# Rework of the FFN's tail: who rounds tile 11, when tile 10 is finished, and how the split last tile is transposed and projected down

A Trainium2 kernel in raw Bass, reviewed for correctness before it was run.

## The reference

~~~python
import numpy as np
import jax
import jax.numpy as jnp
def _softmax(x, axis=-1):
    return jax.nn.softmax(x, axis=axis)
def _gelu(x):
    return jax.nn.gelu(x, approximate=True)
def _silu(x):
    return jax.nn.silu(x)
def _sigmoid(x):
    return jax.nn.sigmoid(x)
def _layernorm(x, axis=-1, eps=1e-05):
    m = jnp.mean(x, axis=axis, keepdims=True)
    v = jnp.var(x, axis=axis, keepdims=True)
    return (x - m) / jnp.sqrt(v + eps)
def _scatter_add(tgt, idx, src, axis=0):
    return tgt.at[idx].add(src)
def _segment_sum(src, seg, n):
    return jax.ops.segment_sum(src, seg, n)
kernel_name = 'mk_flamingo_gated_d1_seqx_r4_f62d6f'
def setup_inputs(seed: int=0):
    np.random.seed(seed)
    _w = jnp.asarray
    def _rec_inputs():
        import jax
        import jax.numpy as jnp
        _rk = jax.random.key(seed)
        x = 7.22e-05 + 1 * jax.random.normal(jax.random.fold_in(_rk, 1), (16, 100, 512), jnp.float32)
        _lenS = 100 - jax.random.randint(jax.random.fold_in(_rk, 7), (16,), 0, max(1, 100 // 4) + 1, jnp.int32)
        _lenS2 = 361 - jax.random.randint(jax.random.fold_in(_rk, 8), (16,), 0, max(1, 361 // 4) + 1, jnp.int32)
        _ctx_2048P = jax.random.normal(jax.random.fold_in(_rk, 11), (16, 16, 512), jnp.float32)
        _ctx_2048c = jax.random.dirichlet(jax.random.fold_in(_rk, 511), 0.3 * jnp.ones((16,), jnp.float32), (16, 361))
        _ctx_2048t = jnp.einsum('bsk,bkd->bsd', _ctx_2048c, _ctx_2048P)
        _ctx_2048t = _ctx_2048t * jax.lax.rsqrt(jnp.mean(jnp.square(_ctx_2048t)) + 1e-12) * 0.953939
        ctx_2048 = 4.13588e-05 + 0.999923 * (_ctx_2048t + 0.3 * jax.random.normal(jax.random.fold_in(_rk, 611), (16, 361, 512), jnp.float32))
        _validS = jnp.arange(100)[None, :] < _lenS[:, None]
        _validS2 = jnp.arange(361)[None, :] < _lenS2[:, None]
        _causal = jnp.tril(jnp.ones((100, 100), dtype=bool))
        mask_BxS2_bf1 = jnp.ones((16, 361), dtype=bool)
        _g = jax.random.normal(jax.random.fold_in(_rk, 9001), (2, 1), jnp.float32)
        _g = jnp.sign(_g) * jnp.maximum(jnp.abs(_g), 1.0) + (_g == 0) * 1.0
        g_xattn = _g[0]
        g_ffn = _g[1]
        return (x, ctx_2048, mask_BxS2_bf1, g_xattn, g_ffn)
    x, ctx_2048, mask_BxS2_bf1, g_xattn, g_ffn = _rec_inputs()
    def _L0_xattn_setup():
        import jax, jax.numpy as jnp
        import numpy as np
        import math
        D_MODEL = 512
        N_Q_HEADS = 16
        N_KV_HEADS = 4
        HEAD_DIM = D_MODEL // N_Q_HEADS
        B = 4
        S = 256
        def _alibi_slopes(num_heads):
            n = 2 ** int(math.floor(math.log2(num_heads)))
            m0 = 2.0 ** (-8.0 / n)
            return m0 ** jnp.arange(1, n + 1, dtype=jnp.float32)
        key = jax.random.key(seed)
        ks = jax.random.split(key, 8)
        xavier = lambda k, fi, fo: jax.random.normal(k, (fi, fo), jnp.float32) * math.sqrt(2.0 / (fi + fo))
        return {'query': jax.random.normal(ks[0], (B, S, D_MODEL), jnp.float32), 'key': jax.random.normal(ks[1], (B, S, D_MODEL), jnp.float32), 'value': jax.random.normal(ks[2], (B, S, D_MODEL), jnp.float32), 'mask': jnp.ones((B, S), dtype=bool), 'Wq': xavier(ks[3], D_MODEL, N_Q_HEADS * HEAD_DIM), 'Wk': xavier(ks[4], D_MODEL, N_KV_HEADS * HEAD_DIM), 'Wv': xavier(ks[5], D_MODEL, N_KV_HEADS * HEAD_DIM), 'Wo': xavier(ks[6], D_MODEL, D_MODEL)}
    _L0_xattn_all = _L0_xattn_setup()
    _L0_xattn_in = {k: v for k, v in _L0_xattn_all.items() if k in ('Wq', 'Wk', 'Wv', 'Wo')}
    del _L0_xattn_all
    def _L0_ffn_setup():
        import jax, jax.numpy as jnp
        import numpy as np
        EPS = 1e-05
        RMS_EPS = 1e-06
        def activation_quant(x, num_bits=8):
            qn = -2 ** (num_bits - 1)
            qp = 2 ** (num_bits - 1) - 1
            xf = x.astype(jnp.float32)
            s = qp / jnp.clip(jnp.max(jnp.abs(xf), axis=-1, keepdims=True), EPS, None)
            return (jnp.clip(jnp.round(xf * s), qn, qp) / s).astype(x.dtype)
        def weight_quant(w):
            wf = w.astype(jnp.float32)
            s = 1.0 / jnp.clip(jnp.mean(jnp.abs(wf)), EPS, None)
            return (jnp.clip(jnp.round(wf * s), -1.0, 1.0) / s).astype(w.dtype)
        def bit_linear(x, w):
            qx = x + jax.lax.stop_gradient(activation_quant(x) - x)
            qw = w + jax.lax.stop_gradient(weight_quant(w) - w)
            return jnp.einsum('bsh,oh->bso', qx, qw)
        def rms_norm(x, weight, eps=RMS_EPS):
            xf = x.astype(jnp.float32)
            var = jnp.mean(xf * xf, axis=-1, keepdims=True)
            return weight * (xf * jax.lax.rsqrt(var + eps)).astype(x.dtype)
        key = jax.random.key(seed)
        k1, k2, k3, k4 = jax.random.split(key, 4)
        B, S, H, I = (2, 512, 512, 2048)
        scale = 1.0 / np.sqrt(H)
        return {'x': jax.random.normal(k1, (B, S, H), dtype=jnp.float32), 'w_gate': jax.random.normal(k2, (I, H), dtype=jnp.float32) * scale, 'w_up': jax.random.normal(k3, (I, H), dtype=jnp.float32) * scale, 'w_down': jax.random.normal(k4, (H, I), dtype=jnp.float32) * (1.0 / np.sqrt(I)), 'ln_weight': jnp.ones((I,), dtype=jnp.float32)}
    _L0_ffn_all = _L0_ffn_setup()
    _L0_ffn_in = {k: v for k, v in _L0_ffn_all.items() if k in ('w_gate', 'w_up', 'w_down', 'ln_weight')}
    del _L0_ffn_all
    return {'x': x, 'ctx_2048': ctx_2048, 'mask_BxS2_bf1': mask_BxS2_bf1, 'g_xattn': g_xattn, 'g_ffn': g_ffn, 'L0_xattn_Wq': _L0_xattn_in['Wq'], 'L0_xattn_Wk': _L0_xattn_in['Wk'], 'L0_xattn_Wv': _L0_xattn_in['Wv'], 'L0_xattn_Wo': _L0_xattn_in['Wo'], 'L0_ffn_w_gate': _L0_ffn_in['w_gate'], 'L0_ffn_w_up': _L0_ffn_in['w_up'], 'L0_ffn_w_down': _L0_ffn_in['w_down'], 'L0_ffn_ln_weight': _L0_ffn_in['ln_weight']}
def reference(x, ctx_2048, mask_BxS2_bf1, g_xattn, g_ffn, L0_xattn_Wq, L0_xattn_Wk, L0_xattn_Wv, L0_xattn_Wo, L0_ffn_w_gate, L0_ffn_w_up, L0_ffn_w_down, L0_ffn_ln_weight):
    import jax
    import jax.numpy as jnp
    def _L0_xattn_ref(query, key, value, mask, Wq, Wk, Wv, Wo):
        import jax, jax.numpy as jnp
        import numpy as np
        import math
        D_MODEL = 512
        N_Q_HEADS = 16
        N_KV_HEADS = 4
        HEAD_DIM = D_MODEL // N_Q_HEADS
        B = 4
        S = 256
        def _alibi_slopes(num_heads):
            n = 2 ** int(math.floor(math.log2(num_heads)))
            m0 = 2.0 ** (-8.0 / n)
            return m0 ** jnp.arange(1, n + 1, dtype=jnp.float32)
        b, q_len, d = query.shape
        kv_len = key.shape[1]
        G = N_KV_HEADS
        Hpg = N_Q_HEADS // G
        dh = HEAD_DIM
        Q = (query @ Wq).reshape(b, q_len, G, Hpg, dh)
        K = (key @ Wk).reshape(b, kv_len, G, dh)
        V = (value @ Wv).reshape(b, kv_len, G, dh)
        Q = Q / math.sqrt(dh)
        scores = jnp.einsum('bqghd,bkgd->bghqk', Q, K)
        rel = jnp.arange(kv_len, dtype=jnp.float32)[None, :] - jnp.arange(q_len, dtype=jnp.float32)[:, None]
        m = _alibi_slopes(N_Q_HEADS).reshape(1, G, Hpg, 1, 1)
        scores = scores + m * rel[None, None, None]
        neg = jnp.finfo(scores.dtype).min
        scores = jnp.where(mask[:, None, None, None, :], scores, neg)
        w = jax.nn.softmax(scores, axis=-1)
        out = jnp.einsum('bghqk,bkgd->bqghd', w, V)
        out = out.reshape(b, q_len, G * Hpg * dh)
        return out @ Wo
    def _L0_ffn_ref(x, w_gate, w_up, w_down, ln_weight):
        import jax, jax.numpy as jnp
        import numpy as np
        EPS = 1e-05
        RMS_EPS = 1e-06
        def activation_quant(x, num_bits=8):
            qn = -2 ** (num_bits - 1)
            qp = 2 ** (num_bits - 1) - 1
            xf = x.astype(jnp.float32)
            s = qp / jnp.clip(jnp.max(jnp.abs(xf), axis=-1, keepdims=True), EPS, None)
            return (jnp.clip(jnp.round(xf * s), qn, qp) / s).astype(x.dtype)
        def weight_quant(w):
            wf = w.astype(jnp.float32)
            s = 1.0 / jnp.clip(jnp.mean(jnp.abs(wf)), EPS, None)
            return (jnp.clip(jnp.round(wf * s), -1.0, 1.0) / s).astype(w.dtype)
        def bit_linear(x, w):
            qx = x + jax.lax.stop_gradient(activation_quant(x) - x)
            qw = w + jax.lax.stop_gradient(weight_quant(w) - w)
            return jnp.einsum('bsh,oh->bso', qx, qw)
        def rms_norm(x, weight, eps=RMS_EPS):
            xf = x.astype(jnp.float32)
            var = jnp.mean(xf * xf, axis=-1, keepdims=True)
            return weight * (xf * jax.lax.rsqrt(var + eps)).astype(x.dtype)
        h = jax.nn.silu(bit_linear(x, w_gate)) * bit_linear(x, w_up)
        h = rms_norm(h, ln_weight)
        return bit_linear(h, w_down)
    x = x + jnp.tanh(g_xattn[0]) * _L0_xattn_ref(_layernorm(x, axis=-1), ctx_2048, ctx_2048, mask_BxS2_bf1, L0_xattn_Wq, L0_xattn_Wk, L0_xattn_Wv, L0_xattn_Wo)
    x = x + jnp.tanh(g_ffn[0]) * _L0_ffn_ref(_layernorm(x, axis=-1), L0_ffn_w_gate, L0_ffn_w_up, L0_ffn_w_down, L0_ffn_ln_weight)
    return x
_drawn_inputs = setup_inputs
def setup_inputs(seed=0):
    import zlib
    import numpy as np
    out = dict(_drawn_inputs(seed))
    spreads = {'L0_ffn_ln_weight': (1.0, 0.2)}
    factors = {}
    for name, (base, spread) in spreads.items():
        noise = np.random.default_rng([zlib.crc32(name.encode()), seed]).standard_normal(out[name].shape)
        drawn = base * np.exp(spread * noise) if base else spread * noise
        out[name] = jnp.asarray(drawn.astype(out[name].dtype))
    for name, factor in factors.items():
        out[name] = (out[name] * factor).astype(out[name].dtype)
    return out
~~~

## The kernel before

This version passed the check below.

Parts that the change does not touch are left out, as marked.

~~~python
from contextlib import ExitStack
import concourse.bass as bass
from concourse import mybir
F32 = mybir.dt.float32
F32R = mybir.dt.float32r
BF16 = mybir.dt.bfloat16
U8 = mybir.dt.uint8
U16 = mybir.dt.uint16
ALU = mybir.AluOpType
ACT = mybir.ActivationFunctionType
AX_X = mybir.AxisListType.X
P = 128
B, SQ, D = 16, 100, 512
SK = 361
SKP = SK + 1
CT_BUFS = 3
G, HPG, DH = 4, 4, 32
H = G * HPG
HQ = HPG * SQ
C = D // P
CTW = C * SK + 1
F = 2048
FC = F // P
NJ = F // 512
T = B * SQ
NT, TAIL = T // P, T % P
KT = 121
KT_AT = [0, 120, 240]
KT_USED = [120, 120, 121]
UNITS = len(KT_AT) * G
PAIRS = H // 2
ROWS_S = 3 * DH + 5
ROWS = ROWS_S + 2
XG = 4
WCH = 3 * C
QCH = 1024
QN = WCH * F // QCH
MASKED = float(2 ** 100)
ROUND = float(1.5 * 2 ** 23)
MIDDLE = 2 ** 14
LN_EPS, Q_EPS, RMS_EPS = 1e-5, 1e-5, 1e-6
ABS_EARLY = 5
ABS_AT = {2: 5, 4: 6, 6: 7, 8: 8, 10: 9, 12: 10, 14: 11}
SCORES_AT = {8 + i: (i // 4, 2 * (i % 4)) for i in range(8)}
QK_STEPS = {5: 0, 9: 1, 13: 2}
SLOTS = 4
LATE_SLOT = 3
STORED_K = 2 * SKP * 4
QUANT_BYTES = QCH * 2
NORMALISE_BEHIND = {3: (0, 1), 5: (2,)}
O_TILES = (2, 3, 4, B)
BEHIND = {0: [("t", 2, 4)],
# ... lines 53 to 59 left out
def flamingo_block(nc, x, ctx_t, mask, gates, wq, wk, wv, wo, w_ffn, ln_w, alibi_q, alibi_k, eye, out):
# ... lines 61 to 178 left out
    q_scratch = nc.dram_tensor("q_scratch", [B, 2, P, HQ], F32, kind="Internal").ap()
    m_scratch = nc.dram_tensor("m_scratch", [B, SK], F32, kind="Internal").ap()
# ... lines 181 to 183 left out
    with ctx:
        def psum(name, shape):
            return ctx.enter_context(nc.psum_tensor(name, shape, F32))
        def sem(name):
            return ctx.enter_context(nc.semaphore(name))
# ... lines 189 to 220 left out
        cth_ready, ctl_ready = sem("cth_ready"), sem("ctl_ready")
        k_done, v_done, v_ready = sem("k_done"), sem("v_done"), sem("v_ready")
        kh_ready, kl_ready = sem("kh_ready"), sem("kl_ready")
        qk_in = [sem(f"qk_in{i}") for i in range(SLOTS)]
        s_done, s_maxed = sem("s_done"), sem("s_maxed")
        nm_split, nm_turned, nm_ready, nm_in = sem("nm_split"), sem("nm_turned"), sem("nm_ready"), sem("nm_in")
        st_done, exp_done = sem("st_done"), sem("exp_done")
        pv_done, o_ready = sem("pv_done"), sem("o_ready")
        log_ready, inv_ready, newton_step = sem("log_ready"), sem("inv_ready"), sem("newton_step")
        o_copied = sem("o_copied")
        lnw_in = sem("lnw_in")
        halves_in = sem("halves_in")
        half_sums, halves_swapped = sem("half_sums"), sem("halves_swapped")
        first_rounded, second_rounded = sem("first_rounded"), sem("second_rounded")
        halves_whole, halves_turned = sem("halves_whole"), sem("halves_turned")
        xb_in = [sem(f"xb_in{i}") for i in range(2)]
        oh_ready, ol_ready, wo_done = sem("oh_ready"), sem("ol_ready"), sem("wo_done")
        x1_ready, ln_step, f_rstd_set = sem("x1_ready"), sem("ln_step"), sem("f_rstd_set")
        xd_ready, scale_step, scales_ready, c_ready = sem("xd_ready"), sem("scale_step"), sem("scales_ready"), sem("c_ready")
        ident_set = sem("ident_set")
        xq_rounded, first_turned, first_ready = sem("xq_rounded"), sem("first_turned"), sem("first_ready")
        x_whole, xq_turned = sem("x_whole"), sem("xq_turned")
        gu_done, silu_done, h_done = sem("gu_done"), sem("silu_done"), sem("h_done")
        sq_done, z_done, zmax_done = sem("sq_done"), sem("z_done"), sem("zmax_done")
        rms_step, rms_sum_set, rms_var_set, rms_set = sem("rms_step"), sem("rms_sum_set"), sem("rms_var_set"), sem("rms_set")
        qs_ready, dq_ready = sem("qs_ready"), sem("dq_ready")
        x1_kept = sem("x1_kept")
        y_rounded = sem("y_rounded")
        y_whole = [sem(f"y_whole{n}") for n in range(2)]
        y_turned = [sem(f"y_turned{n}") for n in range(2)]
        down_done, out_ready = sem("down_done"), sem("out_ready")
# ... lines 252 to 272 left out
        def _(sp):
# ... lines 274 to 279 left out
            for dst, src in ((ident[:, :], eye), (gate_in, gates.rearrange("(a n) -> a n", a=1).broadcast_to([P, 2])),
                             (aq_f[96:101, :, :], alibi_q), (ak_f[96:103, :, :], alibi_k), (mask_u[:, :], mask)):
                sp.dma_start(dst, src).then_inc(const_in, 16)
            sp.dma_start(wq_f[:, :, :], wq).then_inc(wq_in, 16)
            load_x(1)
            for dst, src in ((wk_f, wk), (wv_f, wv)):
                for a in range(C):
                    sp.dma_start(dst[32 * a:32 * a + 32, :, :], src[:, a, :].rearrange("(i c) n -> i c n", c=C)).then_inc(wkv_in, 16)
            load_x(2)
            load_x(3)
# ... lines 290 to 350 left out
            def load_xb(t, par, rows=P):
                if not (isinstance(t, int) and t < 2):
                    sp.wait_ge(x1_ready, t - 1)
                for r in range(0, P, rows):
                    sp.dma_start(xb[par][r:r + rows, :], x_rows[bass.ds(t * P, rows)]).then_inc(xb_in[par], 16)
# ... lines 356 to 362 left out
            sp.dma_start(lnw[:, :], ln_w.rearrange("(a n) -> a n", a=1).broadcast_to([P, F])).then_inc(lnw_in, 16)
            def store_out(t, par, rows=P):
                sp.wait_ge(out_ready, t + 1)
                sp.dma_start(out_rows[bass.ds(t * P, rows)], ob[par][0:rows, :]).then_inc(out_stored[par], 16)
            def turn_y(t, rows=P):
                if not (isinstance(t, int) and t == 0):
                    sp.wait_ge(down_done, t)
                for n in range(2):
                    sp.wait_ge(y_whole[n], t + 1)
                    sp.dma_start_transpose(yq[:, 8 * n:8 * n + 8, 0:rows],
                                           y_int[0:rows, F // 2 * n:F // 2 * (n + 1)]).then_inc(y_turned[n], 16)
            def turn_xq(t, rows=P):
                sp.wait_ge(x_whole, t)
                if t >= 2:
                    sp.wait_ge(gu_done, (t - 1) * NJ)
                sp.dma_start_transpose(xq[t % 2][:, :, 0:rows], x_int[0:rows, :]).then_inc(xq_turned, 16)
            def turn_y_halves():
                sp.wait_ge(halves_whole, 2)
                sp.dma_start_transpose(yq_halves[:, :, :], y_int[:, 0:F // 2]).then_inc(halves_turned, 16)
            load_xb(2, 0)
            turn_xq(1)
            load_xb(3, 1)
            turn_y(0)
            for t in range(1, NT):
                turn_xq(t + 1)
                if t + 3 <= NT:
                    load_xb(t + 3, (t + 3) % 2, P if t + 3 < NT else TAIL)
                if t == 1:
                    sp.wait_ge(pv_done, B * 3)
                    for i in range(2):
                        sp.dma_start(lnw_halves[64 * i:64 * i + 64, :],
                                     ln_w.rearrange("(a n) -> a n", a=2)[i:i + 1].broadcast_to([64, F // 2])).then_inc(halves_in, 16)
                store_out(t - 1, (t - 1) % 2)
                turn_y(t)
            turn_y_halves()
            store_out(NT - 1, 1)
            store_out(NT, 0, TAIL)
            sp.wait_ge(out_stored[0], 16 * 7)
            sp.wait_ge(out_stored[1], 16 * 6)
        @block.gpsimd
        def _(pool):
            def passed():
                pool.sem_inc(pool_passed, 1)
            def x_rstd(s, par, turn):
                pool.wait_ge(mv_done, (s + 1) * XG)
                passed()
                nc.gpsimd.tensor_scalar(var_eps[par][0:SQ, :], mv[par][0:SQ, 1:2 * XG:2], LN_EPS, None, ALU.add).then_inc(var_set, 1)
                pool.wait_ge(var_set, s + 1)
                nc.gpsimd.tensor_tensor(rstd[par][0:SQ, :], var_eps[par][0:SQ, :],
                                        minus_half[0:SQ, :].broadcast_to([SQ, XG]), ALU.pow).then_inc(rstd_set, 1)
# ... lines 413 to 415 left out
            def late_rows():
                pool.wait_ge(kl_ready, B)
                nc.gpsimd.tensor_copy(qs_late[96:101, :, :], qs[0][96:101, :, :]).then_inc(late_set, 1)
                nc.gpsimd.tensor_copy(ks_late[96:103, :, :], ks[0][96:103, :, :]).then_inc(late_set, 1)
                pool.wait_ge(late_set, 2)
            pool.wait_ge(rstd_set, B // XG)
            pool.wait_ge(alibi_set, 6)
            pool.wait_ge(v_done, B - 2)
            def load_quant(n):
                nc.gpsimd.dma_start(quant_in[n % 2][:, :], w_ffn[n // 2, :, n % 2 * QCH:(n % 2 + 1) * QCH]).then_inc(quant_loaded[n % 2], 16)
            def quantise(n):
                buf = quant_in[n % 2][:, :]
                pool.wait_ge(quant_loaded[n % 2], (n // 2 + 1) * 16)
                nc.gpsimd.tensor_scalar(buf, buf, w_scale[:, n // 8:n // 8 + 1], ROUND, ALU.mult, ALU.add).then_inc(quant_step, 1)
                pool.wait_ge(quant_step, n * 2 + 1)
                nc.gpsimd.tensor_scalar(buf, buf, ROUND + 1.0, ROUND - 1.0, ALU.min, ALU.max).then_inc(quant_step, 1)
                pool.wait_ge(quant_step, n * 2 + 2)
                b = min((QUANT_BYTES * (n + 1) - 1) // STORED_K, B - 1)
                pool.wait_ge(qk_in[b % SLOTS], qk_count(b))
                nc.gpsimd.tensor_scalar(w_q[:, n // 2, n % 2 * QCH:(n % 2 + 1) * QCH], buf, -ROUND, 1.0, ALU.add, ALU.mult).then_inc(quant_done, 1)
                if n + 2 < QN:
                    pool.wait_ge(quant_done, n + 1)
# ... lines 438 to 444 left out
            def ln_rstd(t, rows=P):
                pool.wait_ge(ln_step, t * 2 + 2)
                passed()
                nc.gpsimd.tensor_scalar(f_ve[0:rows], f_mv[0:rows, 1:2], LN_EPS, None, ALU.add).then_inc(f_rstd_set, 1)
                pool.wait_ge(f_rstd_set, t * 2 + 1)
                nc.gpsimd.tensor_tensor(f_rstd[0:rows], f_ve[0:rows], minus_half[0:rows], ALU.pow).then_inc(f_rstd_set, 1)
            def o_low(t, rows=P):
                pool.wait_ge(oh_ready, t + 1)
# ... lines 453 to 456 left out
            def weigh(t, par, blocks, rows=P):
                for j in blocks:
                    if j == 0 and not (isinstance(t, int) and t < 2):
                        pool.wait_ge(y_whole[0], t - 1)
                        pool.wait_ge(y_whole[1], t - 1)
                    pool.wait_ge(h_done, t * NJ + (j + 1))
                    c = slice(512 * j, 512 * j + 512)
                    nc.gpsimd.tensor_tensor(z[par][0:rows, c], h[0:rows, c], lnw[0:rows, c], ALU.mult).then_inc(z_done, 1)
            def y_first(t, par, rows=P):
                pool.wait_ge(y_rounded, t * 2 + 1)
                if not (isinstance(t, int) and t == 0):
                    pool.wait_ge(y_turned[0], t * 16)
                passed()
                nc.gpsimd.tensor_scalar(y_int[0:rows, 0:F // 2], z[par][0:rows, 0:F // 2], -ROUND, 1.0, ALU.add, ALU.mult).then_inc(y_whole[0], 1)
            def rms(t, rows=P):
                pool.wait_ge(rms_sum_set, t + 1)
                passed()
                nc.gpsimd.tensor_scalar(f_var[0:rows], f_cc[0:rows], RMS_EPS, None, ALU.add).then_inc(rms_var_set, 1)
                pool.wait_ge(rms_var_set, t + 1)
                nc.gpsimd.tensor_tensor(f_r[0:rows], f_var[0:rows], minus_half[0:rows], ALU.pow).then_inc(rms_set, 1)
            def keep_x1(t, par, turn, rows=P):
                pool.wait_ge(x1_ready, t + 1)
                if not (isinstance(t, int) and t < 2):
                    pool.wait_ge(out_stored[par], turn * 16)
                passed()
                nc.gpsimd.tensor_copy(ob[par][0:rows, :], x1[par][0:rows, :]).then_inc(x1_kept, 1)
            def ffn_step(t, par, turn, rows=P, ahead=P, ahead2=P):
                second = isinstance(t, int) and t == 1
# ... lines 485 to 487 left out
                    y_first(t - 1, 1 - par)
                if ahead and not (isinstance(t, int) and t == 0):
                    ln_rstd(t + 1, ahead)
                weigh(t, par, (1,) if second else (0, 1), rows)
                if ahead2:
                    o_low(t + 2, ahead2)
                weigh(t, par, (2, 3), rows)
                rms(t, rows)
                keep_x1(t, par, turn, rows)
            o_low(0)
            ln_rstd(0)
            o_low(1)
            ln_rstd(1)
            pool.wait_ge(lnw_in, 16)
            ffn_steps(pool, ffn_step)
            y_first(NT - 1, 1)
            rms(NT)
            keep_x1(NT, 0, 6, TAIL)
            pool.wait_ge(first_rounded, 1)
            pool.wait_ge(y_turned[0], NT * 16)
            passed()
            nc.gpsimd.tensor_scalar(y_int[:, 0:512], z[0][:, 0:512], -ROUND, 1.0, ALU.add, ALU.mult).then_inc(halves_whole, 1)
        @block.scalar
        def _(act):
            def copy_high(dst, src, scale=1.0):
                return nc.scalar.activation(dst, src, ACT.Identity, scale=scale)
            def x_high(s):
                for c in range(C):
                    act.wait_ge(xt_done, s * C + (c + 1))
                    if c == 0 and s > 1:
                        act.wait_ge(q_done, (s - 1) * HPG)
                    copy_high(xh[s % 2][:, c, :], bank[c][:, 0:HQ]).then_inc(xh_ready, 1)
            def load_abs(n):
                if n >= 2 and n not in (ABS_EARLY, ABS_EARLY + 1):
# ... lines 522 to 538 left out
            def split_ctx(b):
                act.wait_ge(ct_in[b % CT_BUFS], 16 * (b // CT_BUFS + 1))
                if b >= 2:
                    act.wait_ge(k_done, b - 1)
                copy_high(cth[b % 2][:, :], ct[b % CT_BUFS][:, :]).then_inc(cth_ready, 1)
            act.wait_ge(wq_in, 16)
            copy_high(wq_h[:, :, :], wq_f[:, :, :]).then_inc(wq_high, 1)
            x_high(0)
            act.wait_ge(wkv_in, 32 * C)
            copy_high(wk_h[:, :, :], wk_f[:, :, :]).then_inc(wk_high, 1)
            act.wait_ge(const_in, 80)
            nc.scalar.activation(gate_t, gate_in, ACT.Tanh).then_inc(gate_done, 1)
# ... lines 551 to 567 left out
            def ctx_step(b):
# ... lines 569 to 572 left out
                act.wait_ge(v_done, b + 1)
                copy_high(v_all[:, b, :], bank[2 + b % 2][0:KT, 0:3 * P]).then_inc(v_ready, 1)
                act.wait_ge(k_done, b + 1)
                copy_high(k_all[:, b, 0, :], bank[b % 2][:, 0:SKP]).then_inc(kh_ready, 1)
# ... lines 577 to 666 left out
            for b in range(1, B + 1):
                attention_step(b)
                if b == 9:
                    act.wait_ge(wo_in, 64)
                    copy_high(wo_h[:, :, :], wo_f[:, :, :]).then_inc(wo_high, 1)
                if b == B - 2:
                    act.wait_ge(wo_low, 1)
# ... lines 674 to 683 left out
            def square(t, n, rows):
# ... lines 685 to 689 left out
                nc.scalar.activation(sq_junk[0:rows, :], h[0:rows, F // 2 * n:F // 2 * (n + 1)], ACT.Square,
                                     accum_out=f_ssq[0:rows, n:n + 1]).then_inc(sq_done, 1)
            def y_round(t, par, n, rows=P):
                if n == 0:
                    act.wait_ge(qs_ready, t + 1)
                half = z[par][0:rows, F // 2 * n:F // 2 * (n + 1)]
                nc.scalar.activation(half, half, ACT.Identity, bias=round_up[0:rows],
                                     scale=f_qs[par][0:rows]).then_inc(y_rounded, 1)
            def y_second(t, par, rows=P):
                act.wait_ge(y_rounded, t * 2 + 2)
                if not (isinstance(t, int) and t == 0):
                    act.wait_ge(y_turned[1], t * 16)
                nc.scalar.activation(y_int[0:rows, F // 2:F], z[par][0:rows, F // 2:F], ACT.Identity,
                                     bias=minus_round[0:rows]).then_inc(y_whole[1], 1)
            nc.scalar.preload_act_table_set("silu_and_others")
            def ffn_step(t, par, turn, rows=P, ahead=P, ahead2=P):
# ... lines 706 to 724 left out
                silu(t, par, 2, rows)
                if ahead and behind:
                    xq_round(t + 1, ahead)
                    xq_whole(t + 1, ahead)
                silu(t, par, 3, rows)
                square(t, 0, rows)
                square(t, 1, rows)
            def square_halves(j):
                act.wait_ge(h_done, NT * NJ + (j + 1))
                if j == 0:
                    act.wait_ge(sq_done, NT * 2)
                    act.wait_ge(rms_sum_set, NT)
                c = slice(512 * j, 512 * j + 512)
                nc.scalar.activation(sq_junk[:, c], h[:, c], ACT.Square, accum_out=f_ssq[:, j:j + 1]).then_inc(half_sums, 1)
            ffn_steps(act, ffn_step)
            y_round(NT - 1, 1, 0)
            silu(NT, 0, 0)
            silu(NT, 0, 1)
            square_halves(0)
            square_halves(1)
            y_round(NT - 1, 1, 1)
            y_second(NT - 1, 1)
            act.wait_ge(qs_ready, NT + 1)
            nc.scalar.activation(z[0][:, 0:512], z[0][:, 0:512], ACT.Identity, bias=round_up, scale=f_qs[0]).then_inc(first_rounded, 1)
        @block.vector
        def _(dve):
            nc.vector.memset(minus_half, -0.5)
            nc.vector.memset(minus_round, -ROUND)
            nc.vector.memset(round_mid, ROUND + MIDDLE)
            nc.vector.memset(round_up, ROUND)
            nc.vector.memset(minus_mid, -float(MIDDLE))
            nc.vector.memset(ones_all[:, :], 1.0)
            nc.vector.memset(ones_keys[:, :], 1.0).then_inc(consts_set, 1)
            nc.vector.memset(ct[0][:, C * SK:CTW], 0.0)
            nc.vector.memset(ct[1][:, C * SK:CTW], 0.0)
            nc.vector.memset(ct[2][:, C * SK:CTW], 0.0).then_inc(pads_set, 1)
            def stats_x(s, par):
                if s > 0:
                    dve.wait_ge(x_in[par], 16 * ((s + 1) // 2))
                for k in range(XG):
# ... lines 765 to 775 left out
            def x_low(s):
                for c in range(C):
                    dve.wait_ge(xh_ready, s * C + c + 1)
                    nc.vector.tensor_tensor(xl[s % 2][:, c, :], bank[c][:, 0:HQ], xh[s % 2][:, c, :].bitcast(F32), ALU.subtract).then_inc(xl_ready, 1)
            def q_low(s, heads):
                for h in heads:
# ... lines 782 to 800 left out
            dve.wait_ge(const_in, 80)
            nc.vector.tensor_scalar(mask_r[:, :], mask_u[:, :], -1.0, MASKED, ALU.add, ALU.mult).then_inc(mask_set, 1)
            dve.wait_ge(wk_high, 1)
            nc.vector.tensor_tensor(wk_l[:, :, :], wk_f[:, :, :], wk_h[:, :, :].bitcast(F32), ALU.subtract).then_inc(wk_low, 1)
# ... lines 805 to 887 left out
            def residual(t, par, turn, rows=P):
# ... lines 889 to 894 left out
                nc.vector.scalar_tensor_tensor(out=x1[par][r, :], in0=product[r, :], scalar=gate_t[r, 0:1], in1=xb[par][r, :],
                                               op0=ALU.mult, op1=ALU.add).then_inc(x1_ready, 1)
            def x1_stats(t, par, rows=P):
                dve.wait_ge(x1_ready, t + 1)
                nc.vector.bn_stats(f_bn[0:rows], x1[par][0:rows, :]).then_inc(ln_step, 1)
            def x1_mean_var(t, rows=P):
# ... lines 901 to 928 left out
            def by_up(t, j, rows=P):
                r = slice(0, rows)
                dve.wait_ge(silu_done, t * NJ + (j + 1))
                if j == 0 and not (isinstance(t, int) and t == 0):
                    dve.wait_ge(z_done, t * NJ)
                    dve.wait_ge(sq_done, t * 2)
                nc.vector.tensor_tensor(h[r, 512 * j:512 * j + 512], silu_g[j % 2][r, :], wide[j % 2][r, 1, :], ALU.mult).then_inc(h_done, 1)
            def largest(t, par, n, rows=P):
                r = slice(0, rows)
# ... lines 938 to 940 left out
            def mean_square(t, par, rows=P):
                r = slice(0, rows)
                dve.wait_ge(sq_done, t * 2 + 2)
                dve.wait_ge(c_ready, t * 3 + 3)
                nc.vector.tensor_scalar(f_cc[r], f_ssq[r, 0:1], f_ssq[r, 1:2], f_c2[par][r], ALU.add, ALU.mult).then_inc(rms_sum_set, 1)
            def whole_largest(t, rows=P):
                r = slice(0, rows)
                dve.wait_ge(zmax_done, t * 2 + 2)
                nc.vector.tensor_reduce(f_zm[r], f_zmax[r], AX_X, ALU.max).then_inc(rms_step, 1)
            def h_scales(t, par, rows=P):
                r = slice(0, rows)
                n = t * 4
                dve.wait_ge(rms_set, t + 1)
                nc.vector.tensor_scalar(f_f[r], f_r[r], f_c[par][r], None, ALU.mult).then_inc(rms_step, 1)
                dve.wait_ge(rms_step, n + 2)
                nc.vector.tensor_scalar(f_ym[r], f_zm[r], f_f[r], Q_EPS, ALU.mult, ALU.max).then_inc(rms_step, 1)
                dve.wait_ge(rms_step, n + 3)
                nc.vector.reciprocal(f_yi[r], f_ym[r]).then_inc(rms_step, 1)
                nc.vector.tensor_scalar(f_dq[par][r], f_ym[r], w_dg[r], None, ALU.mult).then_inc(dq_ready, 1)
                dve.wait_ge(rms_step, n + 4)
                nc.vector.tensor_scalar(f_qs[par][r], f_yi[r], f_f[r], 127.0, ALU.mult, ALU.mult).then_inc(qs_ready, 1)
            def second_sublayer(t, par, rows=P):
                r = slice(0, rows)
                dve.wait_ge(down_done, t + 1)
                dve.wait_ge(x1_kept, t + 1)
                nc.vector.scalar_tensor_tensor(out=ob[par][r, :], in0=bank[1][r, :], scalar=f_dq[par][r], in1=ob[par][r, :],
                                               op0=ALU.mult, op1=ALU.add).then_inc(out_ready, 1)
            def ffn_step(t, par, turn, rows=P, ahead=P, ahead2=P):
                first = isinstance(t, int) and t == 0
                second = isinstance(t, int) and t == 1
                if second:
                    by_up(t, 0, rows)
                    by_up(t, 1, rows)
                if ahead and not first:
                    residual(t + 1, 1 - par, (t + 1) // 2 if isinstance(t, int) else turn + par, ahead)
                    x1_stats(t + 1, 1 - par, ahead)
                    x1_mean_var(t + 1, ahead)
                    center(t + 1, 1 - par, ahead)
                if not second:
                    by_up(t, 0, rows)
                if ahead and not first:
                    xd_largest(t + 1, ahead)
                if not second:
                    by_up(t, 1, rows)
                if first:
                    normalise_last()
                if ahead and not first:
                    xq_scales(t + 1, 1 - par, ahead)
                    h_factors(t + 1, 1 - par, ahead)
                by_up(t, 2, rows)
                largest(t, par, 0, rows)
                by_up(t, 3, rows)
                mean_square(t, par, rows)
                largest(t, par, 1, rows)
                whole_largest(t, rows)
                h_scales(t, par, rows)
                if not (isinstance(t, int) and t == 0):
                    second_sublayer(t - 1, 1 - par)
            residual(0, 0, 0)
            x1_stats(0, 0)
            nc.vector.tensor_copy(ident_b[:, :], ident[:, :]).then_inc(ident_set, 1)
            x1_mean_var(0)
            center(0, 0)
            xd_largest(0)
            xq_scales(0, 0)
            h_factors(0, 0)
            for step in range(3):
                normalise(B - 3, step)
            residual(1, 1, 0)
            x1_stats(1, 1)
            x1_mean_var(1)
            for step in range(3):
# ... lines 1013 to 1017 left out
            def weigh_halves(j):
                dve.wait_ge(h_done, NT * NJ + (j + 1))
                if j == 0:
                    dve.wait_ge(halves_in, 32)
                    dve.wait_ge(y_whole[0], NT - 1)
                    dve.wait_ge(y_whole[1], NT - 1)
                c = slice(512 * j, 512 * j + 512)
                nc.vector.tensor_tensor(z[0][:, c], h[:, c], lnw_halves[:, c], ALU.mult).then_inc(z_done, 1)
            def halves_joined():
                dve.wait_ge(z_done, NT * NJ + 2)
                nc.vector.tensor_reduce(f_half[:, 1:2], z[0][:, 0:F // 2], AX_X, ALU.max, apply_absolute_value=True).then_inc(half_sums, 1)
                dve.wait_ge(half_sums, 3)
                nc.vector.tensor_tensor(f_half[:, 0:1], f_ssq[:, 0:1], f_ssq[:, 1:2], ALU.add).then_inc(half_sums, 1)
                dve.wait_ge(halves_swapped, 1)
                nc.vector.tensor_tensor(f_ssq[:, 0:1], f_half[:, 0:1], bank[3][:, 0:1], ALU.add).then_inc(half_sums, 1)
                nc.vector.tensor_tensor(f_zm, f_half[:, 1:2], bank[3][:, 1:2], ALU.max).then_inc(rms_step, 1)
                dve.wait_ge(half_sums, 5)
                nc.vector.tensor_scalar(f_cc, f_ssq[:, 0:1], f_c2[0], None, ALU.mult).then_inc(rms_sum_set, 1)
            def round_halves():
                c = slice(512, 1024)
                dve.wait_ge(qs_ready, NT + 1)
                nc.vector.tensor_scalar(z[0][:, c], z[0][:, c], f_qs[0], ROUND, ALU.mult, ALU.add).then_inc(second_rounded, 1)
                dve.wait_ge(second_rounded, 1)
                dve.wait_ge(y_turned[0], NT * 16)
                nc.vector.tensor_scalar(y_int[:, c], z[0][:, c], -ROUND, 1.0, ALU.add, ALU.mult).then_inc(halves_whole, 1)
            ffn_steps(dve, ffn_step)
            by_up(NT, 0)
            weigh_halves(0)
            by_up(NT, 1)
            weigh_halves(1)
            halves_joined()
            h_scales(NT, 0)
            round_halves()
            second_sublayer(NT - 1, 1)
            second_sublayer(NT, 0, TAIL)
        @block.tensor
        def _(pe):
            def three_pass(dst, pairs):
                last = len(pairs) * 3 - 1
                n = 0
                for (ah, al), (bh, bl) in pairs:
                    for a, b in ((ah, bh), (al, bh), (ah, bl)):
                        mm = nc.tensor.matmul(dst, a, b, start=(n == 0), stop=(n == last))
                        n += 1
                return mm
            def turn_x(s):
                for c in range(C):
                    for k in range(XG):
                        if c == 0:
# ... lines 1067 to 1069 left out
                        mm = nc.tensor.transpose(bank[c][:, k * SQ:(k + 1) * SQ], xt[s % 2][:, k, c * P:(c + 1) * P], ident[0:SQ, 0:SQ])
                    mm.then_inc(xt_done, 1)
            def project_q(s, heads):
                if heads[0] == 0:
# ... lines 1074 to 1088 left out
            def ctx_step(b):
# ... lines 1090 to 1093 left out
                for kt, k0 in enumerate(KT_AT):
                    for c in range(C):
                        mm = nc.tensor.matmul(bank[2 + b % 2][0:KT, kt * P:(kt + 1) * P], tile[:, c * SK + k0:c * SK + k0 + KT],
                                              wv_f[:, c, :], start=(c == 0), stop=(c == C - 1))
                mm.then_inc(v_done, 1)
                pe.wait_ge(ctl_ready, b + 1)
                if b >= 2:
# ... lines 1101 to 1104 left out
            def weight_totals():
                pe.wait_ge(wstat, 1)
                pe.wait_ge(s_maxed, 2 * PAIRS)
                nc.tensor.matmul(wide[1][:, 1, 400:403], ones_all[:, :], w_sum, start=True, stop=True).then_inc(w_total, 1)
            def scores(b, u):
                if u == 0:
# ... lines 1111 to 1117 left out
                for k in range(2):
                    g, h = divmod(2 * u + k, HPG)
                    mm = nc.tensor.matmul(wide[u % 2][0:SQ, k, 0:SKP], qs[b % SLOTS][0:ROWS_S, g, h * SQ:(h + 1) * SQ],
                                          ks[b % SLOTS][0:ROWS_S, g, :], start=True, stop=True)
                mm.then_inc(s_done, 1)
            def scores_t(b, j):
                kt, g = divmod(j, G)
# ... lines 1125 to 1201 left out
            def gate_up(t, par, blocks, rows=P):
                for j in blocks:
# ... lines 1204 to 1209 left out
                    for m in range(2):
                        for c in range(C):
                            mm = nc.tensor.matmul(wide[j % 2][0:rows, m, :], xq[par][:, c, 0:rows],
                                                  w_q[:, m * C + c, 512 * j:512 * j + 512], start=(c == 0), stop=(c == C - 1))
                    mm.then_inc(gu_done, 1)
            def down(t, n, rows=P):
                if n == 0 and not (isinstance(t, int) and t == 0):
                    pe.wait_ge(out_ready, t)
                pe.wait_ge(y_turned[n], t * 16 + 16)
                for k in range(8 * n, 8 * n + 8):
                    mm = nc.tensor.matmul(bank[1][0:rows, :], yq[:, k, 0:rows], w_q[:, 2 * C + k // 4, (k % 4) * D:(k % 4 + 1) * D],
                                          start=(k == 0), stop=(k == FC - 1))
                if n == 1:
                    mm.then_inc(down_done, 1)
            def ffn_step(t, par, turn, rows=P, ahead=P, ahead2=P):
                behind = not (isinstance(t, int) and t == 0)
# ... lines 1226 to 1254 left out
            scores_t(B - 1, 11)
            pe.wait_ge(x1_ready, 2)
            gate_up(0, 0, (1,))
            values_and_sums(B - 1, 2)
            def gate_up_halves(j):
                if j == 0:
                    pe.wait_ge(xq_turned, NT * 16)
                pe.wait_ge(h_done, NT * NJ + (j - 1))
                for m in range(2):
                    for c in range(C):
                        for i in range(2):
                            f0 = 512 * (j + 2 * i)
                            mm = nc.tensor.matmul(wide[j][64 * i:64 * i + 64, m, :], xq[0][:, c, 64 * i:64 * i + 64],
                                                  w_q[:, m * C + c, f0:f0 + 512], start=(c == 0), stop=(c == C - 1),
                                                  tile_position=(0, 64 * i))
                mm.then_inc(gu_done, 1)
            def swap_halves():
                pe.wait_ge(half_sums, 4)
                for i in range(2):
                    mm = nc.tensor.matmul(bank[3][64 * i:64 * i + 64, 0:2], ident[:, 64 - 64 * i:128 - 64 * i], f_half[:, 0:2],
                                          start=True, stop=True, tile_position=(0, 64 * i))
                mm.then_inc(halves_swapped, 1)
            def down_halves():
                pe.wait_ge(out_ready, NT)
                pe.wait_ge(halves_turned, 16)
                for k in range(8):
                    for i in range(2):
                        f = 8 * i + k
                        mm = nc.tensor.matmul(bank[1][0:TAIL, :], yq_halves[:, k, 64 * i:64 * i + 64],
                                              w_q[:, 2 * C + f // 4, (f % 4) * D:(f % 4 + 1) * D],
                                              start=(k + i == 0), stop=(k + i == 8))
                mm.then_inc(down_done, 1)
            ffn_steps(pe, ffn_step)
            gate_up_halves(0)
            gate_up_halves(1)
            swap_halves()
            down(NT - 1, 0)
            down(NT - 1, 1)
            down_halves()
def _constants():
    import numpy as np
    def high(a):
        return (a.view(np.uint32) & np.uint32(0xFFFFF000)).view(np.float32)
    slopes = (np.float32(2.0 ** -0.5) ** np.arange(1, H + 1, dtype=np.float32)).astype(np.float32)
    m = np.repeat(slopes[:, None], SQ, 1)
    mq = (m * np.arange(SQ, dtype=np.float32)[None, :]).astype(np.float32)
    rows_q = np.stack([high(m), m - high(m), -high(mq), high(mq) - mq, np.ones_like(m)])
    keys = np.zeros((1, SKP), np.float32)
    keys[0, :SK] = np.arange(SK)
    one, none = np.ones_like(keys), np.zeros_like(keys)
    rows_k = np.repeat(np.stack([keys, keys, one, one, none, one, one]), G, 1)
    return rows_q.reshape(5, G, HQ), rows_k.reshape(7, G, SKP), np.eye(P, dtype=np.float32)
def kernel(x, ctx_2048, mask_BxS2_bf1, g_xattn, g_ffn, L0_xattn_Wq, L0_xattn_Wk, L0_xattn_Wv, L0_xattn_Wo,
           L0_ffn_w_gate, L0_ffn_w_up, L0_ffn_w_down, L0_ffn_ln_weight):
# ... lines 1309 to 1330 left out
    args = {name: nc.dram_tensor(name, a.shape, mybir.dt.from_np(a.dtype), kind="ExternalInput").ap()
            for name, a in given.items()}
    out = nc.dram_tensor("out", (B, SQ, D), F32, kind="ExternalOutput").ap()
# ... lines 1334 to 1337 left out
~~~

## The change

The end of the kernel is a serial chain, and the change aims to shorten it. Tile 11's rounding is shared between VectorE and ScalarE with GpSimd writing both integer halves, and tile 10's output step moves behind the half-sum exchange. The split tail tile is no longer turned by a DMA transpose. TensorE transposes it into two free PSUM banks, VectorE and ScalarE copy the results out, and its down projection accumulates in `bank[0]` so that it need not wait for tile 11 to leave `bank[1]`.

~~~diff
--- before.py
+++ after.py
@@ -232,8 +232,10 @@
         halves_in = sem("halves_in")
         half_sums, halves_swapped = sem("half_sums"), sem("halves_swapped")
         first_rounded, second_rounded = sem("first_rounded"), sem("second_rounded")
         halves_whole, halves_turned = sem("halves_whole"), sem("halves_turned")
+        last_rounded = sem("last_rounded")
+        first_copied, second_copied = sem("first_copied"), sem("second_copied")
         xb_in = [sem(f"xb_in{i}") for i in range(2)]
         oh_ready, ol_ready, wo_done = sem("oh_ready"), sem("ol_ready"), sem("wo_done")
         x1_ready, ln_step, f_rstd_set = sem("x1_ready"), sem("ln_step"), sem("f_rstd_set")
         xd_ready, scale_step, scales_ready, c_ready = sem("xd_ready"), sem("scale_step"), sem("scales_ready"), sem("c_ready")
@@ -375,11 +377,8 @@
                 sp.wait_ge(x_whole, t)
                 if t >= 2:
                     sp.wait_ge(gu_done, (t - 1) * NJ)
                 sp.dma_start_transpose(xq[t % 2][:, :, 0:rows], x_int[0:rows, :]).then_inc(xq_turned, 16)
-            def turn_y_halves():
-                sp.wait_ge(halves_whole, 2)
-                sp.dma_start_transpose(yq_halves[:, :, :], y_int[:, 0:F // 2]).then_inc(halves_turned, 16)
             load_xb(2, 0)
             turn_xq(1)
             load_xb(3, 1)
             turn_y(0)
@@ -391,11 +390,14 @@
                     sp.wait_ge(pv_done, B * 3)
                     for i in range(2):
                         sp.dma_start(lnw_halves[64 * i:64 * i + 64, :],
                                      ln_w.rearrange("(a n) -> a n", a=2)[i:i + 1].broadcast_to([64, F // 2])).then_inc(halves_in, 16)
-                store_out(t - 1, (t - 1) % 2)
-                turn_y(t)
-            turn_y_halves()
+                if t == NT - 1:
+                    turn_y(t)
+                    store_out(t - 1, (t - 1) % 2)
+                else:
+                    store_out(t - 1, (t - 1) % 2)
+                    turn_y(t)
             store_out(NT - 1, 1)
             store_out(NT, 0, TAIL)
             sp.wait_ge(out_stored[0], 16 * 7)
             sp.wait_ge(out_stored[1], 16 * 6)
@@ -499,9 +501,15 @@
             o_low(1)
             ln_rstd(1)
             pool.wait_ge(lnw_in, 16)
             ffn_steps(pool, ffn_step)
-            y_first(NT - 1, 1)
+            pool.wait_ge(last_rounded, 1)
+            pool.wait_ge(y_turned[0], (NT - 1) * 16)
+            passed()
+            nc.gpsimd.tensor_scalar(y_int[:, 0:F // 2], z[1][:, 0:F // 2], -ROUND, 1.0, ALU.add, ALU.mult).then_inc(y_whole[0], 1)
+            pool.wait_ge(y_rounded, NT * 2 - 1)
+            pool.wait_ge(y_turned[1], (NT - 1) * 16)
+            nc.gpsimd.tensor_scalar(y_int[:, F // 2:F], z[1][:, F // 2:F], -ROUND, 1.0, ALU.add, ALU.mult).then_inc(y_whole[1], 1)
             rms(NT)
             keep_x1(NT, 0, 6, TAIL)
             pool.wait_ge(first_rounded, 1)
             pool.wait_ge(y_turned[0], NT * 16)
@@ -736,17 +744,18 @@
                     act.wait_ge(rms_sum_set, NT)
                 c = slice(512 * j, 512 * j + 512)
                 nc.scalar.activation(sq_junk[:, c], h[:, c], ACT.Square, accum_out=f_ssq[:, j:j + 1]).then_inc(half_sums, 1)
             ffn_steps(act, ffn_step)
-            y_round(NT - 1, 1, 0)
             silu(NT, 0, 0)
             silu(NT, 0, 1)
+            act.wait_ge(qs_ready, NT)
+            y_round(NT - 1, 1, 1)
             square_halves(0)
             square_halves(1)
-            y_round(NT - 1, 1, 1)
-            y_second(NT - 1, 1)
             act.wait_ge(qs_ready, NT + 1)
             nc.scalar.activation(z[0][:, 0:512], z[0][:, 0:512], ACT.Identity, bias=round_up, scale=f_qs[0]).then_inc(first_rounded, 1)
+            act.wait_ge(halves_turned, 2)
+            copy_high(yq_halves[:, 0:4, :], wide[0][:, 0, :].bitcast(BF16)[:, 0:512].rearrange("p (c n) -> p c n", c=4)).then_inc(first_copied, 1)
         @block.vector
         def _(dve):
             nc.vector.memset(minus_half, -0.5)
             nc.vector.memset(minus_round, -ROUND)
@@ -962,9 +971,10 @@
             def second_sublayer(t, par, rows=P):
                 r = slice(0, rows)
                 dve.wait_ge(down_done, t + 1)
                 dve.wait_ge(x1_kept, t + 1)
-                nc.vector.scalar_tensor_tensor(out=ob[par][r, :], in0=bank[1][r, :], scalar=f_dq[par][r], in1=ob[par][r, :],
+                product = bank[0] if isinstance(t, int) and t == NT else bank[1]
+                nc.vector.scalar_tensor_tensor(out=ob[par][r, :], in0=product[r, :], scalar=f_dq[par][r], in1=ob[par][r, :],
                                                op0=ALU.mult, op1=ALU.add).then_inc(out_ready, 1)
             def ffn_step(t, par, turn, rows=P, ahead=P, ahead2=P):
                 first = isinstance(t, int) and t == 0
                 second = isinstance(t, int) and t == 1
@@ -993,9 +1003,12 @@
                 mean_square(t, par, rows)
                 largest(t, par, 1, rows)
                 whole_largest(t, rows)
                 h_scales(t, par, rows)
-                if not (isinstance(t, int) and t == 0):
+                if isinstance(t, int) and t == NT - 1:
+                    dve.wait_ge(qs_ready, NT)
+                    nc.vector.tensor_scalar(z[1][:, 0:F // 2], z[1][:, 0:F // 2], f_qs[1], ROUND, ALU.mult, ALU.add).then_inc(last_rounded, 1)
+                elif not (isinstance(t, int) and t == 0):
                     second_sublayer(t - 1, 1 - par)
             residual(0, 0, 0)
             x1_stats(0, 0)
             nc.vector.tensor_copy(ident_b[:, :], ident[:, :]).then_inc(ident_set, 1)
@@ -1038,17 +1051,22 @@
                 dve.wait_ge(qs_ready, NT + 1)
                 nc.vector.tensor_scalar(z[0][:, c], z[0][:, c], f_qs[0], ROUND, ALU.mult, ALU.add).then_inc(second_rounded, 1)
                 dve.wait_ge(second_rounded, 1)
                 dve.wait_ge(y_turned[0], NT * 16)
-                nc.vector.tensor_scalar(y_int[:, c], z[0][:, c], -ROUND, 1.0, ALU.add, ALU.mult).then_inc(halves_whole, 1)
+                nc.vector.tensor_scalar(y_int[:, c], z[0][:, c], -ROUND, 1.0, ALU.add, ALU.mult).then_inc(second_rounded, 1)
+            def copy_halves():
+                dve.wait_ge(halves_turned, 1)
+                nc.vector.tensor_copy(yq_halves[:, 4:8, :], bank[2][:, :].bitcast(BF16)[:, 0:512].rearrange("p (c n) -> p c n", c=4)).then_inc(second_copied, 1)
             ffn_steps(dve, ffn_step)
             by_up(NT, 0)
             weigh_halves(0)
             by_up(NT, 1)
             weigh_halves(1)
             halves_joined()
+            second_sublayer(NT - 2, 0)
             h_scales(NT, 0)
             round_halves()
+            copy_halves()
             second_sublayer(NT - 1, 1)
             second_sublayer(NT, 0, TAIL)
         @block.tensor
         def _(pe):
@@ -1273,24 +1291,37 @@
                 for i in range(2):
                     mm = nc.tensor.matmul(bank[3][64 * i:64 * i + 64, 0:2], ident[:, 64 - 64 * i:128 - 64 * i], f_half[:, 0:2],
                                           start=True, stop=True, tile_position=(0, 64 * i))
                 mm.then_inc(halves_swapped, 1)
+            def turn_halves(n):
+                if n == 1:
+                    pe.wait_ge(o_copied, B * 2)
+                    pe.wait_ge(second_rounded, 2)
+                else:
+                    pe.wait_ge(halves_whole, 1)
+                dst = (bank[2] if n == 1 else wide[0][:, 0, :])
+                for c in range(4):
+                    mm = nc.tensor.transpose(dst[:, :].bitcast(BF16)[:, c * P:(c + 1) * P], y_int[:, 512 * n + c * P:512 * n + (c + 1) * P], ident_b[:, :])
+                mm.then_inc(halves_turned, 1)
             def down_halves():
-                pe.wait_ge(out_ready, NT)
-                pe.wait_ge(halves_turned, 16)
-                for k in range(8):
+                pe.wait_ge(x1_ready, NT + 1)
+                for k in (4, 5, 6, 7, 0, 1, 2, 3):
+                    if k in (0, 4):
+                        pe.wait_ge(second_copied if k == 4 else first_copied, 1)
                     for i in range(2):
                         f = 8 * i + k
-                        mm = nc.tensor.matmul(bank[1][0:TAIL, :], yq_halves[:, k, 64 * i:64 * i + 64],
+                        mm = nc.tensor.matmul(bank[0][0:TAIL, :], yq_halves[:, k, 64 * i:64 * i + 64],
                                               w_q[:, 2 * C + f // 4, (f % 4) * D:(f % 4 + 1) * D],
-                                              start=(k + i == 0), stop=(k + i == 8))
+                                              start=(k == 4 and i == 0), stop=(k == 3 and i == 1))
                 mm.then_inc(down_done, 1)
             ffn_steps(pe, ffn_step)
             gate_up_halves(0)
             gate_up_halves(1)
             swap_halves()
             down(NT - 1, 0)
             down(NT - 1, 1)
+            turn_halves(1)
+            turn_halves(0)
             down_halves()
 def _constants():
     import numpy as np
     def high(a):
~~~

## The check

The check is the build for the chip, then a run in the instruction-level simulator with its race detector on. The run must end, and the outputs must be finite and agree with the reference within bounds. The ways it can end:

A. it passes
B. a data race: two accesses to the same memory (SBUF, PSUM or DRAM) that nothing orders, a PSUM bank conflict among them
C. a semaphore race: a wait that different increments can meet, or an increment or clear that is not ordered with a wait and can change what the wait sees
D. deadlock or hang: instructions wait on each other for ever, whether the build finds the cycle, the simulator stops, or the run times out
E. NaN or inf turns up in an output or on the way
F. wrong values: finite, but they differ from the reference by more than the check allows
G. a read of memory that was never written or still holds another tile's data, or an access out of bounds
H. the build refuses the kernel: no space, an operand or instruction that the hardware rules do not allow, or a check of the builder such as low-precision accumulation
I. the chip stops the program with an error

## The review, before the run

Constants: NT = 12, TAIL = 64, NJ = 4, B = 16. Tile 12 is the split tile.

**Tile 11 rounding.**
- VectorE rounds `z[1][:, 0:F // 2]` after `dve.wait_ge(qs_ready, NT)`. Its earlier reads in `largest` are closed by the `zmax_done` wait.
- ScalarE rounds the other half. `y_round` waits only when n == 0, so the added `act.wait_ge(qs_ready, NT)` is needed, and it is there.
- `y_rounded` gets 22 from tiles 0 to 10 and one more here. GpSimd waits for `NT * 2 - 1` = 23, which matches.
- Both `y_int` halves wait for `y_turned[n]` at 176, meaning tile 10's transposes have read them.

**`y_whole[1]` has two producers.** ScalarE makes 11 increments and GpSimd the 12th. GpSimd first waits for `y_turned[1]` at 176. That DMA was issued after SP saw `y_whole[1]` at 11, so the 12th cannot precede the 11th. VectorE's wait for `NT - 1` therefore still means tile 10.

**Deferred `second_sublayer(NT - 2, 0)`.**
- It runs before `h_scales(NT, 0)` rewrites `f_dq[0]`.
- `down(NT - 1, 0)` waits for `out_ready` at 11, so `bank[1]` is safe.
- `out_ready` still reaches 13.
- `keep_x1(NT, 0, 6, TAIL)` waits for six stores on parity 0, including tile 10's.
- The skip in `ffn_step` needs t = 11 to be a Python int. That step must differ from the others (no tile 13 for `o_low`), so a static call is very likely.

**Deadlock.**
- SP issues `turn_xq(12)`, then `turn_y(11)`, then `store_out(10)`.
- `turn_y(11)` needs GpSimd, which needs ScalarE's `y_round` after two `silu` calls. Those need the gate matmuls and `xq_turned` at 192, already issued by SP.
- VectorE's `round_halves` needs only the n = 0 transpose, issued before SP waits for `y_whole[1]`.
- GpSimd's `keep_x1` needs store 10, hence `second_sublayer(10)`, which waits for none of GpSimd's remaining work.
- `copy_halves` precedes `second_sublayer(11)`, while TensorE's `turn_halves(1)` itself waits for `o_copied` at `B * 2` and `second_rounded` at 2, not for `second_sublayer(11)`. No cycle.

**Tail transposes.**
- `y_int[:, 512:1024]` is ordered by `second_rounded` at 2, and `[:, 0:512]` by `halves_whole` at 1, now from GpSimd alone. Both writers wait for `y_turned[0]` at 192.
- `halves_turned` is now TensorE-only: 1 means `bank[2]`, 2 means `wide[0][:, 0, :]`. The readers wait for 1 and 2 respectively.
- `wide[0][:, 0, :]` was last read by `silu(NT, 0, 0)`, ordered through `silu_done`, `by_up` and VectorE's later increments. Each `wide` half is its own 2 KiB bank.
- Layout: `yq_halves[:, 4n + c, q]` gets `y_int[q, 512n + 128c + p]`, as the DMA transpose gave.
- The Trainium skill's PSUM page allows a transpose to write its 2-byte input type. Runs of 128 at 256-byte offsets are even and word aligned, and each copy reads only bytes just written.

**`down_halves`.**
- `bank[0]` is free once `x1_ready` reaches 13, since every residual has then been read.
- Order 4..7, 0..3 has one start at (4, 0) and one stop at (3, 1).
- `second_copied` and `first_copied` guard the two halves of `yq_halves`.
- `second_sublayer` reads `bank[0]` only for t == NT, after `down_done` at 13.

**Numerics.** VectorE rounds the product before adding ROUND, as the reference does and as `round_halves` already did. Integers up to 127 are exact in bf16.

**Least trust.**
- `pe.wait_ge(o_copied, B * 2)` depends on a count not shown. Two copies per batch would give exactly 32, while fewer would hang TensorE. VectorE's own use of the bank is ordered by `second_rounded` anyway.
- `ident_b` must still hold the identity this late, so its storage must not be shared with a later buffer. The allocations are not shown.
- Three more semaphores and no new buffers make a space refusal unlikely.

Chances: A 82%, B 5%, C 2%, D 4%, E 1%, F 2%, G 1%, H 3%, I 0%.

Forecast: A

## The result

The version passed the check. It also gave the right result on a Trainium2 chip.

## Which parts matter

Each of these was run through the same check:

- the change without its part at lines 503 to 749 (from `y_first(NT - 1, 1)`) of the kernel before: failed with a data race ("RaceCondition: Single-core race (core 0) / READ(z1_125) without proper synchronization with prior op WRITE(z1_125) which is DVE instruction #656, but this READ is only synchronized with DVE instructions through #655. / Prior Instruction I-3574 : DVE TensorScalarPtr wait:S[qs_ready]>=12 out=[dt.float32@z1_125_set:[[2048, 128], [1, 1024]]] in=[dt.float32@z1_125_set:[[2048, 128], [1, 1024]], dt.float32@small_50_set+144:[[224, 128], [1, 1]], 12582912] op0=AluOpType.mult reverse0=False op1=AluOpType.add reverse1=False apply_transpose=False is_tensor_scalar_ad")
- the change without its part at lines 1042 to 1051 (from `nc.vector.tensor_scalar(y_int[:, c], z[0][:, c], -ROUND, 1.0, ALU.add,`) of the kernel before: deadlocked ("DeadlockException: Deadlock detected! / simulate(): machine quiescent with 6 timeline(s) still parked — deadlock: /   core 0 I-1132: parked on SemWait { wait: SyncWait { sync_type: semaphore, id: 227, ant_name: Some("out_stored0"), wait_mode: sem_ge_imm, wait_value: Some(96), wait_reg: None }, receive_overhead_ns: 8 }")
- the change without its part at lines 1277 to 1293 (from `def down_halves():`) of the kernel before: deadlocked ("DeadlockException: Deadlock detected! / simulate(): machine quiescent with 7 timeline(s) still parked — deadlock: /   core 0 I-2360: parked on SemWait { wait: SyncWait { sync_type: semaphore, id: 185, ant_name: Some("halves_turned"), wait_mode: sem_ge_imm, wait_value: Some(2), wait_reg: None }, receive_overhead_ns: 8 }")

## Why

**Rounding tile 11.** VectorE now writes `z[1][:, 0:F // 2]` in place and raises `last_rounded`. GpSimd opens its tail with `pool.wait_ge(last_rounded, 1)`. The old ScalarE call `y_round(NT - 1, 1, 0)` had to go, because it waits only for `qs_ready` at 12, the very wait VectorE's new write uses.

The run without the part at lines 503 to 749 supports this. The reported write waits for `S[qs_ready]>=12`, covers 1024 elements of `z1` and adds 12582912, which is ROUND. The message does not name the reader; the restored `y_round` fits, being ordered only behind the scales. The operands also show that the `t == NT - 1` branch was built.

**The other half.** `y_round` waits for the scale only when n is 0, so `act.wait_ge(qs_ready, NT)` stands in front of the n = 1 call. GpSimd's `NT * 2 - 1` = 23 is 22 roundings from tiles 0 to 10 plus this one. Keeping 24 would leave GpSimd waiting for an increment that nobody makes (not run).

**Tile 10's output.** `second_sublayer(NT - 2, 0)` moved behind `halves_joined()` and still stands before `h_scales(NT, 0)` rewrites `f_dq[0]`. It supplies `out_ready` 11.

The run without lines 1042 to 1051 loses that call, and the other VectorE edits there too. On TensorE, `down(NT - 1, 0)` stands before the `down_done` increment to 12 and waits for `out_ready` 11. On VectorE, `second_sublayer(NT - 1, 1)` waits for `down_done` 12 before it could raise `out_ready` to 11. Each waits for the other. On SP, `store_out` of tile 10 waits for `out_ready` 11. GpSimd's `keep_x1(NT, 0, 6, TAIL)` waits for that store: 6 * 16 = 96, the printed `out_stored0` value.

The order on TensorE matters as well. `swap_halves()` stands ahead of `down(NT - 1, 0)`, and `halves_joined()` waits for `halves_swapped` before tile 10 can be finished. The reverse order would close a cycle (not run).

**Tail transposes.** `halves_turned` now comes only from `turn_halves`, with n = 1 first. Count 1 therefore means `bank[2]` and count 2 means `wide[0][:, 0, :]`, as the two readers assume. Swapping the calls would let VectorE copy `bank[2]` too early (not run).

In the run without lines 1277 to 1293, `turn_halves` is gone and SP's `turn_y_halves` stays removed. ScalarE's wait for 2 stands after the rounding that raises `first_rounded`, and no instruction anywhere raises the semaphore. That is the printed parked wait.

**Accumulation order.** The k order is now 4 to 7, then 0 to 3, so start moved to `k == 4 and i == 0`. With the old `k + i == 0`, the ninth matmul would clear the written bits and drop the first eight products. The Trainium skill's PSUM page says such a mistake gives wrong numbers and no error (not run).

**`bank[0]`.** The projection waits for `x1_ready` 13, after every residual. Only `t == NT` reads `bank[0]` in `second_sublayer`.

**What is not settled.** Each left-out part spans several edits, so no run isolates a single wait. The SP reordering and the `bank[0]` selection in `second_sublayer` were not varied, and the `o_copied` wait was left out only together with all of `turn_halves`. By reading, the old SP order would only delay tile 11's transpose. The allocation of `ident_b`, the counting of `o_copied` and the residual's choice of bank lie in lines left out; the pass shows only that they are consistent.

## On a chip

A simulator pass leaves open what silicon does with the 2-byte transposes into PSUM and with PSUM collisions; the Trainium skill's PSUM page says a transpose writes whole 4-byte words and that each element lands at its own address when pairs are aligned, as the runs of 128 here are. The reported right result on a Trainium2 chip answers this for that run; nothing shown covers repeated runs or other timing.

## The review in hindsight

The forecast was right. The deciding step was counting each reused semaphore by producer: `y_rounded` at 23, the two producers of `y_whole[1]`, `out_ready` reaching 13, and `halves_turned` as "TensorE-only: 1 means `bank[2]`, 2 means `wide[0][:, 0, :]`". The left-out runs fail around three of the things it traced: the order on `z[1]`, tile 10's `out_ready` and the producer of `halves_turned`.

One gap is real. The deadlock section concludes "No cycle." without following the link that the deferred step created. `second_sublayer(NT - 2, 0)` now sits behind `halves_joined()`, which waits for `halves_swapped`, while `down(NT - 1, 0)` waits for `out_ready` 11. What keeps this safe is that `swap_halves()` precedes `down(NT - 1, 0)` in the TensorE list. The conclusion held, but that line was not cited.

It also said that `keep_x1` needs store 10, hence tile 10's output step, "which waits for none of GpSimd's remaining work". The store itself now stands behind `turn_y(11)` on SP, which needs GpSimd's two `y_whole` increments. Those precede `keep_x1` on GpSimd, so this is safe too.

## What to carry to other kernels

When work moves from one engine to another, check that the old owner's instruction is gone and that the new consumer waits for the new producer; a shared earlier semaphore such as the scale's does not order the two. When a step that raises a counter is deferred, list every wait on that count and place each in its engine's code order against what the deferred step itself waits for. When a semaphore's producer is replaced, recount every threshold on it, and when accumulation order changes, move the start flag to the matmul now issued first.
